# Slot budget and operand lifetime in the first gate/up pass: smaller staging tiles for scales and zero points, and when the transposed activations are given up

A Trainium2 kernel in Tile, reviewed for correctness before it was run.

## The reference

~~~python
import numpy as np
import jax
import jax.numpy as jnp
def _softmax(x, axis=-1):
    return jax.nn.softmax(x, axis=axis)
def _gelu(x):
    return jax.nn.gelu(x, approximate=True)
def _silu(x):
    return jax.nn.silu(x)
def _sigmoid(x):
    return jax.nn.sigmoid(x)
def _layernorm(x, axis=-1, eps=1e-05):
    m = jnp.mean(x, axis=axis, keepdims=True)
    v = jnp.var(x, axis=axis, keepdims=True)
    return (x - m) / jnp.sqrt(v + eps)
def _scatter_add(tgt, idx, src, axis=0):
    return tgt.at[idx].add(src)
def _segment_sum(src, seg, n):
    return jax.ops.segment_sum(src, seg, n)
kernel_name = 'mk_macaron_d1_jaxref_r4_fa7043'
def setup_inputs(seed: int=0):
    np.random.seed(seed)
    _w = jnp.asarray
    def _L0_attn_setup():
        import jax, jax.numpy as jnp
        import numpy as np
        N_STATE = 64
        SEQ_L = 1024
        BATCH, HCH = (16, 128)
        DT_MIN, DT_MAX = (0.001, 0.1)
        def _make_DPLR_HiPPO(N):
            P = np.sqrt(1 + 2 * np.arange(N))
            A = P[:, None] * P[None, :]
            A = np.tril(A) - np.diag(np.arange(N))
            nhippo = -A
            p = 0.5 * np.sqrt(2 * np.arange(1, N + 1) + 1.0)
            q = 2 * p
            S = nhippo + p[:, None] * q[None, :]
            Lambda, V = np.linalg.eig(S)
            Vc = V.conj().T
            p_t = Vc @ p
            q_t = Vc @ q.conj()
            return (Lambda, p_t, q_t, Vc)
        def _ri(z):
            return np.stack([z.real, z.imag], axis=-1).astype(np.float32)
        def _cplx(x_ri):
            return x_ri[..., 0] + 1j * x_ri[..., 1]
        def _s4_kernel(Lambda, p, q, B, Ct, step, L):
            Omega = jnp.exp(-2j * jnp.pi * (jnp.arange(L) / L))
            g = 2.0 / step * ((1.0 - Omega) / (1.0 + Omega))
            c = 2.0 / (1.0 + Omega)
            denom = g[:, None] - Lambda[None, :]
            cauchy = lambda v: (v[None, :] / denom).sum(-1)
            k00 = cauchy(Ct.conj() * B)
            k01 = cauchy(Ct.conj() * p)
            k10 = cauchy(q.conj() * B)
            k11 = cauchy(q.conj() * p)
            at_roots = c * (k00 - k01 * (1.0 / (1.0 + k11)) * k10)
            return jnp.fft.ifft(at_roots, L).real
        key = jax.random.key(seed)
        k_u, k_ct, k_b, k_d, k_ls = jax.random.split(key, 5)
        Lambda, p, q, Vc = _make_DPLR_HiPPO(N_STATE)
        u = jax.random.normal(k_u, (BATCH, HCH, SEQ_L), dtype=jnp.float32)
        Ct_ri = jax.random.normal(k_ct, (1, N_STATE, 2), dtype=jnp.float32) / np.sqrt(N_STATE)
        Bp = jax.random.normal(k_b, (N_STATE, 1), dtype=jnp.float32) / np.sqrt(N_STATE)
        D = jax.random.uniform(k_d, (1,), dtype=jnp.float32)
        log_step = jax.random.uniform(k_ls, (1,), dtype=jnp.float32, minval=np.log(DT_MIN), maxval=np.log(DT_MAX))
        return {'u': u, 'Lambda_ri': jnp.asarray(_ri(Lambda)), 'p_ri': jnp.asarray(_ri(p)), 'q_ri': jnp.asarray(_ri(q)), 'Vc_ri': jnp.asarray(_ri(Vc)), 'Ct_ri': Ct_ri, 'Bp': Bp, 'D': D, 'log_step': log_step}
    _L0_attn_in = _L0_attn_setup()
    def _L0_ffn_setup():
        import jax, jax.numpy as jnp
        import numpy as np
        HID = 1024
        INTER = 2752
        BITS = 4
        PACK = 8
        MAXQ = 15
        GROUP = 128
        def _dequant(qweight, scales, qzeros, g_idx):
            shifts = jnp.arange(PACK, dtype=jnp.uint32) * BITS
            qw = qweight.astype(jnp.uint32)
            w = (qw[:, None, :] >> shifts[None, :, None] & MAXQ).reshape(-1, qweight.shape[1])
            qz = qzeros.astype(jnp.uint32)
            z = ((qz[:, :, None] >> shifts[None, None, :] & MAXQ) + 1).reshape(qzeros.shape[0], -1)
            s = scales[g_idx]
            return (w.astype(scales.dtype) - z[g_idx].astype(scales.dtype)) * s
        key = jax.random.key(seed)
        ks = jax.random.split(key, 16)
        def qw(k, K, N):
            return jax.random.randint(k, (K // PACK, N), 0, 2147483647, dtype=jnp.int32)
        def qz(k, G, N):
            return jax.random.randint(k, (G, N // PACK), 0, 2147483647, dtype=jnp.int32)
        def sc(k, G, N):
            return jax.random.uniform(k, (G, N), jnp.float32, 0.001, 0.01)
        Gk = HID // GROUP
        Gd = INTER // GROUP
        return {'x': jax.random.normal(ks[0], (4, 512, HID), jnp.float32), 'gate_qweight': qw(ks[1], HID, INTER), 'gate_scales': sc(ks[2], Gk, INTER), 'gate_qzeros': qz(ks[3], Gk, INTER), 'gate_g_idx': (jnp.arange(HID) // GROUP).astype(jnp.int32), 'up_qweight': qw(ks[4], HID, INTER), 'up_scales': sc(ks[5], Gk, INTER), 'up_qzeros': qz(ks[6], Gk, INTER), 'up_g_idx': (jnp.arange(HID) // GROUP).astype(jnp.int32), 'down_qweight': qw(ks[7], INTER, HID), 'down_scales': sc(ks[8], Gd, HID), 'down_qzeros': qz(ks[9], Gd, HID), 'down_g_idx': (jnp.arange(INTER) // GROUP).astype(jnp.int32)}
    _L0_ffn_in = _L0_ffn_setup()
    _d = {'L0_attn_u': _L0_attn_in['u'], 'L0_attn_Lambda_ri': _L0_attn_in['Lambda_ri'], 'L0_attn_p_ri': _L0_attn_in['p_ri'], 'L0_attn_q_ri': _L0_attn_in['q_ri'], 'L0_attn_Vc_ri': _L0_attn_in['Vc_ri'], 'L0_attn_Ct_ri': _L0_attn_in['Ct_ri'], 'L0_attn_Bp': _L0_attn_in['Bp'], 'L0_attn_D': _L0_attn_in['D'], 'L0_attn_log_step': _L0_attn_in['log_step'], 'L0_ffn_gate_qweight': _L0_ffn_in['gate_qweight'], 'L0_ffn_gate_scales': _L0_ffn_in['gate_scales'], 'L0_ffn_gate_qzeros': _L0_ffn_in['gate_qzeros'], 'L0_ffn_gate_g_idx': _L0_ffn_in['gate_g_idx'], 'L0_ffn_up_qweight': _L0_ffn_in['up_qweight'], 'L0_ffn_up_scales': _L0_ffn_in['up_scales'], 'L0_ffn_up_qzeros': _L0_ffn_in['up_qzeros'], 'L0_ffn_up_g_idx': _L0_ffn_in['up_g_idx'], 'L0_ffn_down_qweight': _L0_ffn_in['down_qweight'], 'L0_ffn_down_scales': _L0_ffn_in['down_scales'], 'L0_ffn_down_qzeros': _L0_ffn_in['down_qzeros'], 'L0_ffn_down_g_idx': _L0_ffn_in['down_g_idx']}
    _x0 = _d['L0_attn_u']
    _d['L0_attn_u'] = jax.random.normal(jax.random.fold_in(jax.random.key(seed), 1), (2, 1024, 1024), dtype=_x0.dtype)
    del _x0
    return _d
def reference(L0_attn_u, L0_attn_Lambda_ri, L0_attn_p_ri, L0_attn_q_ri, L0_attn_Vc_ri, L0_attn_Ct_ri, L0_attn_Bp, L0_attn_D, L0_attn_log_step, L0_ffn_gate_qweight, L0_ffn_gate_scales, L0_ffn_gate_qzeros, L0_ffn_gate_g_idx, L0_ffn_up_qweight, L0_ffn_up_scales, L0_ffn_up_qzeros, L0_ffn_up_g_idx, L0_ffn_down_qweight, L0_ffn_down_scales, L0_ffn_down_qzeros, L0_ffn_down_g_idx):
    def _L0_attn_ref(u, Lambda_ri, p_ri, q_ri, Vc_ri, Ct_ri, Bp, D, log_step):
        import jax, jax.numpy as jnp
        import numpy as np
        N_STATE = 64
        SEQ_L = 1024
        BATCH, HCH = (16, 128)
        DT_MIN, DT_MAX = (0.001, 0.1)
        def _make_DPLR_HiPPO(N):
            P = np.sqrt(1 + 2 * np.arange(N))
            A = P[:, None] * P[None, :]
            A = np.tril(A) - np.diag(np.arange(N))
            nhippo = -A
            p = 0.5 * np.sqrt(2 * np.arange(1, N + 1) + 1.0)
            q = 2 * p
            S = nhippo + p[:, None] * q[None, :]
            Lambda, V = np.linalg.eig(S)
            Vc = V.conj().T
            p_t = Vc @ p
            q_t = Vc @ q.conj()
            return (Lambda, p_t, q_t, Vc)
        def _ri(z):
            return np.stack([z.real, z.imag], axis=-1).astype(np.float32)
        def _cplx(x_ri):
            return x_ri[..., 0] + 1j * x_ri[..., 1]
        def _s4_kernel(Lambda, p, q, B, Ct, step, L):
            Omega = jnp.exp(-2j * jnp.pi * (jnp.arange(L) / L))
            g = 2.0 / step * ((1.0 - Omega) / (1.0 + Omega))
            c = 2.0 / (1.0 + Omega)
            denom = g[:, None] - Lambda[None, :]
            cauchy = lambda v: (v[None, :] / denom).sum(-1)
            k00 = cauchy(Ct.conj() * B)
            k01 = cauchy(Ct.conj() * p)
            k10 = cauchy(q.conj() * B)
            k11 = cauchy(q.conj() * p)
            at_roots = c * (k00 - k01 * (1.0 / (1.0 + k11)) * k10)
            return jnp.fft.ifft(at_roots, L).real
        L = u.shape[-1]
        Lambda = _cplx(Lambda_ri)
        p = _cplx(p_ri)
        q = _cplx(q_ri)
        Vc = _cplx(Vc_ri)
        Ct = _cplx(Ct_ri).reshape(-1)
        B = (Vc @ Bp.astype(Vc.dtype)).reshape(-1)
        step = jnp.exp(log_step)[0]
        K = _s4_kernel(Lambda, p, q, B, Ct, step, L).astype(u.dtype)
        n = 2 * L
        y = jnp.fft.irfft(jnp.fft.rfft(u, n=n) * jnp.fft.rfft(K, n=n), n=n)[..., :L]
        return y + D[0] * u
    def _L0_ffn_ref(x, gate_qweight, gate_scales, gate_qzeros, gate_g_idx, up_qweight, up_scales, up_qzeros, up_g_idx, down_qweight, down_scales, down_qzeros, down_g_idx):
        import jax, jax.numpy as jnp
        import numpy as np
        HID = 1024
        INTER = 2752
        BITS = 4
        PACK = 8
        MAXQ = 15
        GROUP = 128
        def _dequant(qweight, scales, qzeros, g_idx):
            shifts = jnp.arange(PACK, dtype=jnp.uint32) * BITS
            qw = qweight.astype(jnp.uint32)
            w = (qw[:, None, :] >> shifts[None, :, None] & MAXQ).reshape(-1, qweight.shape[1])
            qz = qzeros.astype(jnp.uint32)
            z = ((qz[:, :, None] >> shifts[None, None, :] & MAXQ) + 1).reshape(qzeros.shape[0], -1)
            s = scales[g_idx]
            return (w.astype(scales.dtype) - z[g_idx].astype(scales.dtype)) * s
        Wg = _dequant(gate_qweight, gate_scales, gate_qzeros, gate_g_idx)
        Wu = _dequant(up_qweight, up_scales, up_qzeros, up_g_idx)
        Wd = _dequant(down_qweight, down_scales, down_qzeros, down_g_idx)
        xf = x.reshape(-1, x.shape[-1])
        h = jax.nn.silu(xf @ Wg) * (xf @ Wu)
        out = h @ Wd
        return out.reshape(x.shape[:-1] + (Wd.shape[1],))
    x = L0_attn_u
    x = x + 0.5 * _L0_ffn_ref(_layernorm(x, axis=-1), L0_ffn_gate_qweight, L0_ffn_gate_scales, L0_ffn_gate_qzeros, L0_ffn_gate_g_idx, L0_ffn_up_qweight, L0_ffn_up_scales, L0_ffn_up_qzeros, L0_ffn_up_g_idx, L0_ffn_down_qweight, L0_ffn_down_scales, L0_ffn_down_qzeros, L0_ffn_down_g_idx)
    x = x + _L0_attn_ref(_layernorm(x, axis=-1), L0_attn_Lambda_ri, L0_attn_p_ri, L0_attn_q_ri, L0_attn_Vc_ri, L0_attn_Ct_ri, L0_attn_Bp, L0_attn_D, L0_attn_log_step)
    x = x + 0.5 * _L0_ffn_ref(_layernorm(x, axis=-1), L0_ffn_gate_qweight, L0_ffn_gate_scales, L0_ffn_gate_qzeros, L0_ffn_gate_g_idx, L0_ffn_up_qweight, L0_ffn_up_scales, L0_ffn_up_qzeros, L0_ffn_up_g_idx, L0_ffn_down_qweight, L0_ffn_down_scales, L0_ffn_down_qzeros, L0_ffn_down_g_idx)
    return x
~~~

## The kernel before

This version deadlocked:

~~~text
DeadlockException: Deadlock detected!
Tile xTh_0_1_292 (needed by I-299, InstTensorCopy from kernel.py::173) is waiting for a slot of tag 'xT' of pool 'xT' (bufs=2); all of that tag's slots are held by xTh_0_1_254, xTl_0_1_255.
If the tiles on a line above must be live at the same time, raise bufs= for their tag or give some of them another tag.
  line 1110, in kernel: with _tile.TileContext(nc) as tc:
~~~

Parts that the change does not touch are left out, as marked.

~~~python
import math
from contextlib import ExitStack
import concourse.bass as bass
import concourse.tile as tile
from concourse import mybir
from concourse.masks import make_identity
from concourse._compat import with_exitstack
F32 = mybir.dt.float32
BF16 = mybir.dt.bfloat16
I32 = mybir.dt.int32
U8 = mybir.dt.uint8
F32R = mybir.dt.float32r
AF = mybir.ActivationFunctionType
ALU = mybir.AluOpType
AX = mybir.AxisListType
PSUM = bass.MemoryType.PSUM
DRAM = bass.MemoryType.DRAM
P = 128
HID = 1024
INTER = 2752
TOK = 2048
TB = 512
NT = TB // P
NC = HID // P
NF = (INTER + P - 1) // P
GK = 8
GD = 21
TW = 6
WIDE = INTER // P
HALF = INTER - WIDE * P
WAVES = [list(range(3 * w, 3 * w + 3)) for w in range(5)] + [[15, 16], [17, 18], [19, 20]]
STEPS = [(w, g) for w in range(len(WAVES)) for g in range(GK)]
NH = HID // 512
NST = 64
EPS = 1e-5
# ... lines 36 to 38 left out
ROUND = 12582912.0
# ... lines 40 to 73 left out
):
    nc = tc.nc
    def in_written_order(*engines):
        last = {}
        for ins in list(nc.cur_bb.bb.instructions):
            if ins.engine in engines:
                if ins.engine in last:
                    tc.add_manual_dep(
# ... lines 82 to 91 left out
    const = ctx.enter_context(tc.tile_pool(name="const", bufs=1))
    small = ctx.enter_context(tc.tile_pool(name="small", bufs=2))
    xpool = ctx.enter_context(tc.tile_pool(name="x", bufs=10))
    xtpool = ctx.enter_context(tc.tile_pool(name="xT", bufs=2))
    hpool = ctx.enter_context(tc.tile_pool(name="h", bufs=2 * NF))
    wpool = ctx.enter_context(tc.tile_pool(name="w", bufs=6))
    gpool = ctx.enter_context(tc.tile_pool(name="g", bufs=2))
    ypool = ctx.enter_context(tc.tile_pool(name="y", bufs=4))
    apool = ctx.enter_context(tc.tile_pool(name="acc", bufs=6, space=PSUM))
    ppool = ctx.enter_context(tc.tile_pool(name="ps", bufs=2, space=PSUM))
    dpool = ctx.enter_context(tc.tile_pool(name="dram", bufs=1, space=DRAM))
    def bank(name):
        return ppool.tile([P, 512], F32, tag="ps", name=name)
    def acc(name):
        return apool.tile([P, 512], F32, tag="acc", name=name)
    def t4(name):
        return xpool.tile([P, HID], F32, tag="x", name=name)
    def t2(name, dt=F32):
        return hpool.tile([P, 512], dt, tag="h", name=name)
    ident = const.tile([P, P], F32, tag="ident", name="ident")
    make_identity(nc, ident)
    row_t = const.tile([P, 1], F32, tag="row", name="row_t")
    shift_t = const.tile([P, 1], I32, tag="shift", name="shift_t")
    x = {}
    ln = {}
    def load_x(b, src):
        x[b] = []
        for t in range(NT):
            xt = t4(f"x_{b}_{t}")
            nc.sync.dma_start(xt, src[t])
            x[b].append(xt)
    def rows_of(dram, b):
        return [dram[bass.ds(b * TB + t * P, P), :] for t in range(NT)]
    def moments(b, k, then=None):
        name = f"{b}_{k}"
        stats = small.tile([P, NT, 2, 6], F32, tag="stats", name=f"stats_{name}")
        mv = small.tile([P, NT, 2], F32, tag="mv", name=f"mv_{name}")
# ... lines 129 to 134 left out
        ve = small.tile([P, NT], F32, tag="ve", name=f"ve_{name}")
        nc.vector.tensor_scalar(ve, mv[:, :, 1], EPS, None, ALU.add)
        r = small.tile([P, NT], F32, tag="r", name=f"r_{name}")
        half = small.tile([P, NT], I32, tag="half", name=f"half_{name}")
# ... lines 139 to 143 left out
    def deviations(b, k, sign=1.0):
        mv, ve, r = ln.pop(b)
        e = small.tile([P, NT], F32, tag="e", name=f"e_{b}_{k}")
        for three in (3.0, 12.0, 768.0):
# ... lines 148 to 150 left out
        nc.vector.tensor_scalar(r, r, -sign / 8192, None, ALU.mult)
        for t in range(NT):
            ln[b, t] = (mv[:, t, 0:1], r[:, t : t + 1], k)
    def normalized(b, t):
        m, r, k = ln[b, t]
        n = t4(f"xn_{b}_{k}_{t}")
        nc.vector.tensor_scalar(n, x[b][t], m, r, ALU.subtract, ALU.mult)
        return n
    def turned(n, half, name, bank=bank):
        ps = bank(name)
        for k in range(4):
            nc.tensor.transpose(ps[:, bass.ts(k, P)], n[:, bass.ts(4 * half + k, P)], ident)
        return ps.rearrange("p (c t) -> p c t", c=4)
    pieces = {}
    def turn(b, t, n, half, bank=bank):
        k = ln[b, t][2]
        if b not in pieces:
            pieces[b] = [
                xtpool.tile([P, NC, TB], F32R, tag="xT", name=f"xT{w}_{b}_{k}") for w in ("h", "l")
            ]
        hi, lo = (a[:, 4 * half : 4 * half + 4, bass.ts(t, P)] for a in pieces[b])
        ps = turned(n, half, f"pt_{b}_{k}_{t}_{half}", bank)
        nc.scalar.copy(hi, ps)
        nc.vector.tensor_tensor(lo, ps, hi.bitcast(F32), ALU.subtract)
    UNITS = 2 * WIDE + 1
    rat = const.tile([P, UNITS, GK], F32, tag="rat", name="rat")
    ratd = const.tile([P, NC, GD], F32, tag="ratd", name="ratd")
    s_gu = const.tile([P, UNITS, GK], F32, tag="s_gu", name="s_gu")
    s_dn = const.tile([P, NC, GD], F32, tag="s_dn", name="s_dn")
    z_dram = dpool.tile([2 * GK, INTER], BF16, tag="z", name="z_dram")
    zd_dram = dpool.tile([GD, HID], BF16, tag="zd", name="zd_dram")
    ok = const.tile([P, 8], F32, tag="ok", name="ok")
    flag = const.tile([1, 1], I32, tag="flag", name="flag")
    SEG = 8
    SEGD = 4
    def zero_points():
        n, nd = INTER // 8 // SEG, HID // 8 // SEGD
        z = t2("zq").bitcast(I32)[:, : n + nd]
        nc.gpsimd.memset(z, 0)
        for i, src in enumerate((gate_qz, up_qz)):
            own = slice(GK * SEG * i, GK * SEG * (i + 1))
            nc.scalar.dma_start(z[own, :n], src.rearrange("g (s n) -> (g s) n", s=SEG))
        nc.scalar.dma_start(z[: GD * SEGD, n:], down_qz.rearrange("g (s n) -> (g s) n", s=SEGD))
        zi = t4("zi").bitcast(I32)[:, : 8 * (n + nd)]
        for k in range(8):
            nc.vector.tensor_scalar(
                zi.rearrange("p (a k) -> p k a", k=8)[:, k, :],
                z,
                4 * k,
                15,
                ALU.logical_shift_right,
                ALU.bitwise_and,
            )
        tab = t2("ztab").bitcast(BF16)[:, : 8 * (n + nd)]
        nc.vector.tensor_scalar(tab, zi, 1.0, None, ALU.add)
        nc.scalar.dma_start(z_dram.rearrange("g (s n) -> (g s) n", s=SEG), tab[:, : 8 * n])
        nc.scalar.dma_start(
            zd_dram.rearrange("g (s n) -> (g s) n", s=SEGD), tab[: GD * SEGD, 8 * n :]
        )
    def inverse(inv, s, name):
        sq = t2(f"sq_{name}")[:, : s.shape[1]]
        nc.vector.tensor_tensor(sq, s, s, ALU.mult)
        nc.vector.scalar_tensor_tensor(inv, sq, 2.0**-60, s, ALU.is_lt, ALU.add)
        nc.vector.reciprocal(inv, inv)
    def scales(k0, k1, queue=nc.sync):
        n = k1 - k0
        row = t4(f"srow_{k0}")
        for m, src in enumerate((gate_s, up_s)):
            queue.dma_start(row[m * GK : (m + 1) * GK, : n * P], src[:, k0 * P : k1 * P])
        ps = bank(f"ps_s{k0}")
        u0, u1 = 2 * k0, 2 * k1
        for k in range(n):
            nc.tensor.transpose(
                ps[:, bass.ts(k, 2 * GK)], row[: 2 * GK, bass.ts(k, P)], ident[: 2 * GK, : 2 * GK]
            )
        if k1 == WIDE:
            row = t2("srow_half")
            for m, src in enumerate((gate_s, up_s)):
                queue.dma_start(row[:GK, m * HALF : (m + 1) * HALF], src[:, WIDE * P :])
            nc.tensor.transpose(ps[:, bass.ts(2 * n, GK)], row[:GK, :P], ident[:GK, :GK])
            u1 = UNITS
        s = s_gu[:, u0:u1]
        flat = lambda a: a.rearrange("p u g -> p (u g)")
        nc.vector.tensor_copy(flat(s), ps[:, : (u1 - u0) * GK])
        inv = t2(f"inv_{k0}")[:, : (u1 - u0) * GK]
        inverse(inv, flat(s), k0)
        own = rat[:, u0:u1]
        inv = inv.rearrange("p (u g) -> p u g", g=GK)
        nc.vector.tensor_tensor(own[:, :, : GK - 1], s[:, :, : GK - 1], inv[:, :, 1:], ALU.mult)
        nc.vector.tensor_copy(own[:, :, GK - 1 :], s[:, :, GK - 1 :])
    def scales_down():
        ps = bank("ps_d")
        for i in range(2):
            row = t2(f"drow_{i}")
            nc.sync.dma_start(row[:GD], down_s[:, bass.ts(i, 512)])
            for k in range(4):
                nc.tensor.transpose(
                    ps[:, bass.ts(4 * i + k, GD)], row[:GD, bass.ts(k, P)], ident[:GD, :GD]
                )
        n = NC * GD
        flat = s_dn.rearrange("p c g -> p (c g)")
        nc.vector.tensor_copy(flat, ps[:, :n])
        inv = t2("inv_d")[:, :n]
        inverse(inv, flat, "d")
        inv = inv.rearrange("p (c g) -> p c g", c=NC)
        nc.vector.tensor_tensor(
            ratd[:, :, : GD - 1], s_dn[:, :, : GD - 1], inv[:, :, 1:], ALU.mult
        )
        nc.vector.tensor_scalar(ratd[:, :, GD - 1 :], s_dn[:, :, GD - 1 :], 0.5, None, ALU.mult)
    def in_range(s, col):
        n = s.shape[1]
        sq = t2(f"rs_{col}")[:, :n]
        nc.vector.tensor_tensor(sq, s, s, ALU.mult)
        for k, (op, lim) in enumerate(((ALU.is_ge, 2.0**-60), (ALU.is_le, 2.0**60))):
            t = t2(f"rg_{col}_{k}")[:, :n]
            nc.vector.tensor_scalar(t, sq, lim, None, op)
            nc.vector.tensor_reduce(ok[:, col + k : col + k + 1], t, AX.X, ALU.min)
    def in_order():
        nc.gpsimd.memset(ok, 1.0)
        in_range(s_gu.rearrange("p u g -> p (u g)"), 0)
        in_range(s_dn.rearrange("p c g -> p (c g)"), 2)
        ix = t4("ix")
        for dst, src, o in ((row_t, c_row, HID - 2), (shift_t.bitcast(F32), c_shift.bitcast(F32), HID - 1)):
            nc.sync.dma_start(ix[:, o : o + 1], src)
            nc.gpsimd.tensor_copy(dst, ix[:, o : o + 1])
        raw = ix.bitcast(I32)[:32, : 3 * P].rearrange("p (i k) -> p i k", i=3)
        nc.gpsimd.memset(raw, GD - 1)
        for i, src in enumerate((gate_idx, up_idx)):
            nc.sync.dma_start(raw[:GK, i, :], src.rearrange("(g k) -> g k", k=P))
        full = INTER // P
        nc.sync.dma_start(raw[:full, 2, :], down_idx[: full * P].rearrange("(g k) -> g k", k=P))
        nc.sync.dma_start(raw[full : full + 1, 2, : INTER - full * P], down_idx[full * P :].unsqueeze(0))
        f = t4("ixf")[:32, : 3 * P].rearrange("p (i k) -> p i k", i=3)
        nc.vector.tensor_copy(f, raw)
        nc.vector.tensor_scalar(f, f, float(GD - 1), None, ALU.min)
        want = small.tile([32, 1], F32, tag="want", name="want")
        nc.vector.tensor_scalar(want, row_t[:32], float(GD - 1), None, ALU.min)
        nc.vector.tensor_scalar(f, f, want, None, ALU.is_equal)
        nc.vector.tensor_reduce(
            ok[:GK, 4:5], f[:GK, 0:2].rearrange("p i k -> p (i k)"), AX.X, ALU.min
        )
        nc.vector.tensor_reduce(ok[: full + 1, 5:6], f[: full + 1, 2], AX.X, ALU.min)
        all_ok = small.tile([P, 1], F32, tag="all_ok", name="all_ok")
        nc.vector.tensor_reduce(all_ok, ok[:, 0:6], AX.X, ALU.min)
        ps = bank("ps_ok")
        nc.tensor.matmul(ps[:1, :1], all_ok, ok[:, 6:7], start=True, stop=True)
        nc.vector.tensor_scalar(flag, ps[:1, :1], P - 0.5, None, ALU.is_lt)
    def units(w):
        got = [2 * f + i for i in range(2) for f in WAVES[w]]
        return got + [2 * WIDE] * (w == len(WAVES) - 1)
    width_of = lambda w: len(units(w)) * P
    w_q = [
        dpool.tile([HID, width_of(w)], F32, tag=f"wq{w}", name=f"wq{w}") for w in range(len(WAVES))
    ]
    wd_q = [dpool.tile([INTER, 512], F32, tag=f"wdq{a}", name=f"wdq{a}") for a in range(NH)]
    def columns(w):
        f0, f1 = WAVES[w][0], WAVES[w][-1] + 1
        got = [(i, f0 * P, f1 * P) for i in range(2)]
        if w == len(WAVES) - 1:
            got += [(i, WIDE * P, INTER) for i in range(2)]
        o = 0
        for i, lo, hi in got:
            yield slice(o, o + hi - lo), i, lo, hi
            o += hi - lo
    first_tile = wpool.tile([P, width_of(0)], F32R, tag="w", name="w_0_0")
    packed = {}
    NIBBLES = 0x0F0F0F0F
    def fetch(w):
        raw = t4(f"raw_{w}").bitcast(I32)[:, : width_of(w)]
        for own, i, lo, hi in columns(w):
            nc.sync.dma_start(raw[:, own], (gate_qw, up_qw)[i][:, lo:hi])
        packed[w] = [raw, None]
    def fetch_zeros(w):
        z = t4(f"z_{w}").bitcast(BF16)[:, : width_of(w)]
        for own, i, lo, hi in columns(w):
            src = z_dram[GK * i : GK * i + GK, lo:hi]
            nc.sync.dma_start(z[:, own], src.unsqueeze(1).to_broadcast([GK, 16, hi - lo]))
        packed[w][1] = z
    def bytes_of(raw, even):
        nc.vector.tensor_scalar(even, raw, NIBBLES, None, ALU.bitwise_and)
        nc.vector.tensor_scalar(raw, raw, 4, NIBBLES, ALU.logical_shift_right, ALU.bitwise_and)
        view = lambda a: a.bitcast(U8).rearrange("p (n k) -> p k n", k=4)
        return view(even), view(raw)
    def split(w):
        raw = packed[w][0]
        even = t4(f"even_{w}").bitcast(I32)[:, : width_of(w)]
        packed[w][0] = bytes_of(raw, even)
    def dequantize(w, j):
        parts, z = packed[w]
        q = wpool.tile([P, width_of(w)], F32R, tag="w", name=f"q_{w}_{j}")
        src = parts[j % 2][:, j // 2, :]
        nc.vector.tensor_tensor(q, src, z, ALU.subtract)
        dst = w_q[w].rearrange("(r j) n -> j r n", j=8)[j]
        nc.sync.dma_start(dst, q.bitcast(F32))
        if w == 0:
            nc.sync.dma_start(first_tile[j:P:8].bitcast(F32), q[: P // 8].bitcast(F32))
        if j == 7:
            packed.pop(w)
    def fetch_down(a, rt):
        n = min(P, INTER // 8 - rt * P)
        cs = bass.ts(a, 512)
        both = t4(f"rawd_{a}_{rt}").bitcast(I32)[:n].rearrange("p (i n) -> p i n", i=2)
        nc.sync.dma_start(both[:, 0], down_qw[rt * P : rt * P + n, cs])
        z = t4(f"zd_{a}_{rt}").bitcast(BF16)[:n, :512]
        g0 = 8 * rt
        full = min(8, GD - g0)
        src = zd_dram[g0 : g0 + full, cs]
        nc.sync.dma_start(z[: 16 * full], src.unsqueeze(1).to_broadcast([full, 16, 512]))
        if n > 16 * full:
            rest = n - 16 * full
            nc.sync.dma_start(z[16 * full :], zd_dram[GD - 1 : GD, cs].to_broadcast([rest, 512]))
        packed[a, rt] = (both, z)
    def split_down(a, rt):
        both, z = packed[a, rt]
        packed[a, rt] = (bytes_of(both[:, 0], both[:, 1]), z)
    def dequantize_down(a, rt, j):
        parts, z = packed[a, rt]
        n = z.shape[0]
        q = wpool.tile([P, 512], F32R, tag="w", name=f"qd_{a}_{rt}_{j}")[:n]
        nc.vector.tensor_tensor(q, parts[j % 2][:, j // 2, :], z, ALU.subtract)
        rows = wd_q[a][8 * P * rt : 8 * P * rt + 8 * n]
        nc.sync.dma_start(rows.rearrange("(r j) n -> j r n", j=8)[j], q.bitcast(F32))
        if j == 7:
            packed.pop((a, rt))
    def first_weights(up, dn, at):
        for w in range(1, len(WAVES)):
            s0 = 8 * w - 12
            at(up, max(0, s0 - 3), lambda w=w: (fetch(w), fetch_zeros(w)))
            at(up, max(0, s0 - 1), lambda w=w: split(w))
            for j in range(8):
                s = s0 + j if w > 1 else (1, 2, 3, 3, 4, 4, 5, 5)[j]
                at(up, s, lambda w=w, j=j: dequantize(w, j))
        s0 = len(STEPS) - 12
        when = lambda n: (up, s0 + n) if n < 12 else (dn, (5 * (n - 12)) // 6)
        for n in range(6 * 8):
            k, j = divmod(n, 8)
            a, rt = divmod(k, 3)
            if j == 0:
                at(*when(max(0, n - 3)), lambda a=a, rt=rt: fetch_down(a, rt))
                at(*when(max(0, n - 1)), lambda a=a, rt=rt: split_down(a, rt))
            at(*when(n), lambda a=a, rt=rt, j=j: dequantize_down(a, rt, j))
    AHEAD = 3
    def load_w(j, s):
        if j == s == 0:
            return first_tile
        w, g = STEPS[s]
        t = wpool.tile([P, width_of(w)], F32R, tag="w", name=f"w_{j}_{s}")
        nc.sync.dma_start(t.bitcast(F32), w_q[w][bass.ts(g, P), :])
        return t
    def load_down(j, a, f):
        t = wpool.tile([P, 512], F32R, tag="w", name=f"wd_{j}_{a}_{f}")
        m = width(f)
        for o in range(0, P, m):
            nc.sync.dma_start(t[o : o + m].bitcast(F32), wd_q[a][f * P : f * P + m, :])
        return t
    h = {}
    def scaled(on_act, dst, src, sc):
        if on_act:
            nc.scalar.activation(dst, src, AF.Copy, scale=sc)
        else:
            nc.vector.tensor_tensor(dst, src, sc.to_broadcast([P, TB]), ALU.mult)
    def gate_up(j, b, hooks):
        hi, lo = pieces.pop(b)
        ps = {}
        ready = {s: load_w(j, s) for s in range(AHEAD)}
        for s, (wi, g) in enumerate(STEPS):
            if s + AHEAD < len(STEPS):
                ready[s + AHEAD] = load_w(j, s + AHEAD)
            for hook in hooks.get(s, ()):
                hook()
            w = ready.pop(s)
            fs = WAVES[wi]
            n = len(fs)
            order = [(2 * f + i, i * n + u) for u, f in enumerate(fs) for i in range(2)]
            if wi == len(WAVES) - 1:
                order.append((2 * WIDE, 2 * n))
            for pos, (unit, col) in enumerate(order):
                if g == 0:
                    ps[unit] = acc(f"pg_{j}_{unit}")
                p = ps[unit]
                for k, part in enumerate((lo, hi)):
                    nc.tensor.matmul(
                        p,
                        w[:, bass.ts(col, P)],
                        part[:, g, :],
                        start=(g == 0 and k == 0),
                        stop=(g == GK - 1 and k == 1),
                        skip_group_check=True,
                    )
                if g < GK - 1:
                    on_act = unit % 2 == 0 or (j == 0 and pos == 1 and g % 4 < 3)
                    if unit == 2 * WIDE:
                        on_act = g % 2 == 0
                    scaled(on_act, p, p, rat[:, unit, g : g + 1])
                elif unit == 2 * WIDE:
                    gated_half(j, ps.pop(unit))
                elif unit % 2:
                    gated(j, unit // 2, ps.pop(unit - 1), ps.pop(unit))
    def gated(j, f, pg, pu):
        g = gpool.tile([P, TB], F32, tag="g", name=f"g_{j}_{f}")
        nc.scalar.activation(g, pg, AF.Silu, scale=rat[:, 2 * f, GK - 1 :])
        hf = gpool.tile([P, TB], F32, tag="hf", name=f"hf_{j}_{f}")
        last = rat[:, 2 * f + 1, GK - 1 :]
        nc.vector.scalar_tensor_tensor(hf, pu, last, g, ALU.mult, ALU.mult)
        hi = hpool.tile([P, TB], F32R, tag="h", name=f"hh_{j}_{f}")
        nc.gpsimd.tensor_copy(hi, hf)
        lo = hpool.tile([P, TB], F32R, tag="h", name=f"hl_{j}_{f}")
        nc.gpsimd.tensor_tensor(lo, hf, hi.bitcast(F32), ALU.subtract)
        h[f] = (hi, lo)
    def gated_half(j, p):
        last = rat[:, 2 * WIDE, GK - 1 :]
        low, high = slice(0, HALF), slice(HALF, P)
        g = gpool.tile([P, TB], F32, tag="g", name=f"g_{j}_half")
        nc.scalar.activation(g[high], p[low], AF.Silu, scale=last[low])
        hf = gpool.tile([P, TB], F32, tag="hf", name=f"hf_{j}_half")
        nc.vector.scalar_tensor_tensor(hf[high], p[high], last[high], g[high], ALU.mult, ALU.mult)
        both = hpool.tile([P, TB], F32R, tag="h", name=f"hb_{j}")
        nc.vector.tensor_copy(both[high], hf[high])
        nc.vector.tensor_tensor(both[low], hf[high], both[high].bitcast(F32), ALU.subtract)
        h[WIDE] = (both,)
    yT = {}
    def down(j, b, hooks):
        steps = [(a, f) for a in range(NH) for f in range(NF)]
        ready = {d: load_down(j, *steps[d]) for d in range(AHEAD)}
        for d, (a, f) in enumerate(steps):
            if d + AHEAD < len(steps):
                ready[d + AHEAD] = load_down(j, *steps[d + AHEAD])
            for hook in hooks.get(d, ()):
                hook()
            w = ready.pop(d)
            if f == 0:
                ps = [acc(f"po_{j}_{a}_{c}") for c in range(4)]
            for c in range(4):
                for k, part in enumerate(reversed(h[f])):
                    nc.tensor.matmul(
                        ps[c],
                        w[:, bass.ts(c, P)],
                        part,
                        start=(f == 0 and k == 0),
                        stop=(f == NF - 1),
                        skip_group_check=True,
                    )
                on_act = c % 2 == 0 or (j == 0 and c == 1 and f % 4 < 3)
                if f < GD - 1:
                    scaled(on_act, ps[c], ps[c], ratd[:, 4 * a + c, f : f + 1])
                elif f == NF - 1:
                    y = ypool.tile([P, TB], F32, tag="y", name=f"y_{j}_{a}_{c}")
                    scaled(on_act, y, ps[c], ratd[:, 4 * a + c, GD - 1 :])
                    yT[a, c] = y
        h.clear()
    def back(b, a, t):
        ps = bank(f"pb_{b}_{a}_{t}")
        for c in range(4):
            nc.tensor.transpose(ps[:, bass.ts(c, P)], yT[a, c][:, bass.ts(t, P)], ident)
        part = x[b][t][:, bass.ts(a, 512)]
        nc.vector.tensor_tensor(part, part, ps, ALU.add)
    toeplitz = const.tile([P, HID], F32, tag="toeplitz", name="toeplitz")
    k_dram = dpool.tile([1, P - 1 + HID], F32, tag="k", name="k_dram")
    s4 = {}
    def s4_poles():
        vc = t4("s4_vc").rearrange("p (c m) -> p c m", c=8)
        free = vc[:, 4:8, :].rearrange("p c m -> p (c m)")
        used = [0]
        def tiny(n=1, dt=F32):
            used[0] += n
# ... lines 516 to 525 left out
        nc.sync.dma_start(ls, log_step.partition_broadcast(P))
        rows = [t4("s4_sin"), t4("s4_cos")]
        for i in range(2):
            nc.sync.dma_start(rows[i], c_rows[i].partition_broadcast(P))
# ... lines 530 to 548 left out
        nc.vector.tensor_scalar(neg, vec[:, 0, :], -1.0, None, ALU.mult)
        dr = t4("s4_dr")
        nc.scalar.activation(dr, cs, AF.Copy, scale=neg[:, 0:1])
        di = sn
# ... lines 553 to 558 left out
        yield
        sq = t4("s4_sq")
        nc.vector.tensor_tensor(sq, di, di, ALU.mult)
        yield
# ... lines 563 to 599 left out
    def s4_roots():
        ps = bank("s4_sums")
        for c in range(NC):
# ... lines 603 to 608 left out
            )
        work = t4("s4_work")
        used = [0]
        def tiny(n):
# ... lines 613 to 660 left out
    def s4_response():
        tables = [t4("s4_tc"), t4("s4_ts")]
        for i in range(2):
            nc.sync.dma_start(tables[i], c_dft[:, i, :])
        ps = bank("s4_k")
        for r in range(8):
            for i in range(2):
# ... lines 668 to 673 left out
                )
        k = t4("s4_response")
        d, none = k[:1, 8:9], k[:1, P : 2 * P - 1]
        nc.sync.dma_start(d, dskip.unsqueeze(0))
# ... lines 678 to 683 left out
    def s4_toeplitz():
        both = [t4("s4_rows"), t4("s4_turn")]
        rows, turn = both[0], both[1][:, :P]
        nc.gpsimd.memset(turn, 0.0)
# ... lines 688 to 698 left out
        for i in range(NH):
# ... lines 700 to 702 left out
            if i:
                nc.vector.tensor_copy(dst, ps)
            else:
                nc.scalar.copy(dst, ps)
    def s4_tables():
# ... lines 708 to 714 left out
    def convolve(b, t, lhsT, name):
        for nh in range(2):
# ... lines 717 to 719 left out
            for c in range(last + 1):
                lo = max(P * c, 512 * nh)
                nc.tensor.matmul(
                    ps[:, lo - 512 * nh :],
                    lhsT(c),
                    toeplitz[:, lo - P * c : end - P * c],
                    start=(c == 0),
                    stop=(c == last),
# ... lines 728 to 730 left out
    def turn_whole(n, name):
        s = t4(name).rearrange("p (c t) -> p c t", c=NC)
        for half in range(2):
            ps = turned(n, half, f"{name}_{half}")
            dst = s[:, 4 * half : 4 * half + 4, :]
            if half:
                nc.vector.tensor_copy(dst, ps)
            else:
                nc.scalar.copy(dst, ps)
        return s
    def general():
        w_f = [
            dpool.tile([P, 2, NC, width(f)], F32, tag=f"wf{f}", name=f"wf{f}") for f in range(NF)
        ]
        wd_f = [dpool.tile([width(f), HID], F32, tag=f"wdf{f}", name=f"wdf{f}") for f in range(NF)]
        def one_hot(dst, idx_dram, n, groups, packed, name):
            raw = t4(f"ix_{name}")
            i = raw[:, :n].bitcast(I32)
            nc.sync.dma_start(i, idx_dram.partition_broadcast(P))
            f = t4(f"if_{name}")[:, :n]
            nc.vector.tensor_copy(f, i)
            neg = raw[:, :n]
# ... lines 753 to 759 left out
        def gather_table(dst, s_dram, z_dram, groups, n, name):
            s = t4(f"s_{name}")[:, :n]
            nc.gpsimd.memset(s, 0.0)
            for k in range(3):
                nc.sync.dma_start(s[32 * k : 32 * k + groups, :], s_dram)
            z = small.tile([P, P], I32, tag="z", name=f"z_{name}")[96:P, : n // 8]
# ... lines 766 to 774 left out
            for k in range(1, 3):
                for lo in range(k, 3):
                    rows = slice(32 * lo, 32 * lo + 32)
                    nc.vector.tensor_tensor(s[rows, :], s[rows, :], dst[rows, :], ALU.subtract)
                    nc.vector.tensor_copy(dst[rows, :], s[rows, :])
        def table(s_dram, z_dram, groups, n, name):
            tab = t2(f"tab_{name}").bitcast(BF16)
            gather_table(tab[:, :n], s_dram, z_dram, groups, n, name)
            return tab
        def weights(part, lhsT_of, rhs_of, n, parts, name):
            view = lambda ps: ps[: part.shape[0], : n * parts]
            for what, rows, op in (("z", slice(96, P), ALU.subtract), ("s", slice(0, 96), ALU.mult)):
                ps = bank(f"p{what}_{name}")
                for k in range(parts):
# ... lines 789 to 795 left out
                    )
                src = part.bitcast(I32) if what == "z" else part
                nc.vector.tensor_tensor(part, src, view(ps), op)
        oh = []
        for i, ix in enumerate((gate_idx, up_idx)):
            o = t2(f"oh_{i}").bitcast(BF16)
            one_hot(o, ix, HID, GK, True, f"{i}")
            oh.append(o)
        for f in range(NF):
# ... lines 805 to 813 left out
            for i, src in enumerate((gate_qw, up_qw)):
                qw = t2(f"qw_{f}_{i}").bitcast(I32)[:, :m]
                nc.sync.dma_start(qw, src[:, f * P : f * P + m])
                for a in range(2):
                    w = t2(f"w1_{f}_{i}_{a}")[:, : 4 * m]
                    for j in range(4):
                        nc.vector.tensor_scalar(
# ... lines 821 to 840 left out
        for c0 in range(0, INTER, HID):
            n = min(HID, INTER - c0)
            o = t2(f"ohd_{c0}").bitcast(BF16)
            one_hot(o[:, :n], down_idx[c0 : c0 + n], n, GD, False, f"d{c0}")
            ohd.append(o)
        for f in range(NF):
            m = width(f)
            wd = t4(f"wd1_{f}")
            wi = wd.bitcast(I32)[:m]
            for k in range(8):
# ... lines 851 to 872 left out
        def feed_forward(b, k):
            moments(b, k)
            deviations(b, k)
            xt = [t2(f"xt_{b}_{k}_{c}") for c in range(NC)]
            for t in range(NT):
                packed_rows(normalized(b, t), t, xt, f"pp_{b}_{k}")
            hs = []
            for f in range(NF):
                m = width(f)
                got = []
                for i in range(2):
                    ps = acc(f"pf_{b}_{k}_{f}_{i}")
                    for a in range(2):
                        w = t2(f"wl_{b}_{k}_{f}_{i}_{a}").rearrange("p (j n) -> p j n", j=4)
                        w = w[:, :, :m]
                        nc.sync.dma_start(w, w_f[f][:, i, 4 * a : 4 * a + 4, :])
# ... lines 889 to 894 left out
                g = gpool.tile([P, TB], F32, tag="g", name=f"gf_{b}_{k}_{f}")
                nc.scalar.activation(g[:m], got[0][:m], AF.Silu)
                hf = t2(f"hf_{b}_{k}_{f}")
                nc.vector.tensor_tensor(hf[:m], g[:m], got[1][:m], ALU.mult)
                hs.append(hf)
            for t0 in range(0, NT, 2):
                ps = {(t, nh): acc(f"pd_{b}_{k}_{t}_{nh}") for t in (t0, t0 + 1) for nh in range(2)}
                for f in range(NF):
                    m = width(f)
                    wd = t4(f"wdl_{b}_{k}_{t0}_{f}")
                    nc.sync.dma_start(wd[:m], wd_f[f])
                    for (t, nh), p in ps.items():
# ... lines 907 to 918 left out
        for b in range(TOK // TB):
# ... lines 920 to 927 left out
            for t, dst in enumerate(rows_of(out, b)):
                nc.sync.dma_start(dst, x[b][t])
            x.pop(b)
    x_dram = [dpool.tile([P, HID], F32, tag=f"xs{t}", name=f"xs{t}") for t in range(TOK // P)]
    saved = lambda b: x_dram[b * NT : (b + 1) * NT]
    JOBS = [(0, 1), (1, 1), (0, 3), (1, 3), (2, 1), (3, 1), (2, 3), (3, 3)]
    def fast():
        for j, (b, k) in enumerate(JOBS):
            prev = JOBS[j - 1] if j else None
            after = JOBS[j + 1] if j + 1 < len(JOBS) else None
            up, dn = {}, {}
            def at(hooks, s, f):
                hooks.setdefault(s, []).append(f)
            if prev:
# ... lines 942 to 944 left out
                if pk == 1:
                    late = 30 if j == 1 else 0
                    at(up, 4, lambda: moments(pb, 2))
                    at(up, 5, lambda: deviations(pb, 2))
# ... lines 949 to 951 left out
                    def swap(t):
                        s4x[t] = turn_whole(s4n.pop(t), f"st_{pb}_{t}")
                    def conv(t):
                        s = s4x.pop(t)
                        convolve(pb, t, lambda c: s[:, c, :], f"{pb}_{t}")
                    for t in range(NT):
# ... lines 958 to 965 left out
                    at(up, late + 28, save)
                else:
                    def store():
                        for t, dst in enumerate(rows_of(out, pb)):
                            nc.sync.dma_start(dst, x[pb][t])
                        x.pop(pb)
                    at(up, 4, store)
            if j == 0:
                for s, k0, k1 in ((2, 3, 11), (12, 11, 19), (20, 19, WIDE)):
                    at(up, s, lambda k0=k0, k1=k1: scales(k0, k1))
                at(up, 28, scales_down)
                for t in range(NT):
# ... lines 978 to 985 left out
            if after:
                ab, ak = after
                if ak == 1:
                    at(up, 55 if j == 0 else 6, lambda: load_x(ab, rows_of(u, ab)))
                    stage, o = (dn, 0) if j == 0 else (up, 44)
                    at(stage, o, lambda: moments(ab, 1))
                    at(stage, o + 1, lambda: deviations(ab, 1))
                an = {}
                def anorm(t):
                    an[t] = normalized(ab, t)
                o = 3 if j == 0 else 0
                for t in range(NT):
                    at(dn, o + 1 + 4 * t, lambda t=t: anorm(t))
                    at(dn, o + 2 + 4 * t, lambda t=t: turn(ab, t, an[t], 0))
                    at(dn, o + 4 + 4 * t, lambda t=t: turn(ab, t, an[t], 1))
            at(dn, 21, lambda: load_x(b, rows_of(u, b) if k == 1 else saved(b)))
            for t in range(NT):
                at(dn, NF + 5 + 4 * t, lambda t=t: back(b, 0, t))
# ... lines 1004 to 1009 left out
    zero_points()
    x[0] = [t4(f"x_0_{t}") for t in range(NT)]
    for t, src in enumerate(rows_of(u, 0)):
        nc.sync.dma_start(x[0][t], src)
# ... lines 1014 to 1017 left out
    def less_mean(t, m):
        n = t4(f"xn_0_1_{t}")
        nc.scalar.activation(n, x[0][t], AF.Identity, bias=m, scale=-1.0)
        first.append(n)
# ... lines 1022 to 1034 left out
    in_written_order(mybir.EngineType.Activation)
    x.pop(0)
    fast()
    in_written_order(mybir.EngineType.DVE)
# ... lines 1039 to 1042 left out
_INS = [
# ... lines 1044 to 1065 left out
_OUTS = [((2, 1024, 1024), "float32")]
def _constants():
    import numpy as _np
    L = HID
# ... lines 1070 to 1089 left out
def kernel(**inputs):
# ... lines 1091 to 1099 left out
    for name, a in given.items():
        arrays[f"in_{name}_dram"] = a
        args.append(
            nc.dram_tensor(
# ... lines 1104 to 1106 left out
    for i, (shape, dtype) in enumerate(_OUTS):
        dt = _mybir.dt.from_np(_np.dtype(dtype))
        args.append(nc.dram_tensor(f"out_{i}_dram", shape, dt, kind="ExternalOutput").ap())
# ... lines 1110 to 1115 left out
~~~

## The change

The first feed-forward job starts its gate/up matmuls while the second half of the transposed, normalized activations is still being produced by hooks inside the step loop. The pair of `xT` tiles therefore stays registered in `pieces` until the loop ends, so those hooks write into the existing pair. The short scale rows and the zero-point tiles move from the ten-slot `x` tag to the `h` tag, which is nearly empty early in the first job. This leaves `x` slots for the four normalized tiles and the two weight waves in preparation.

~~~diff
--- before.py
+++ after.py
@@ -213,9 +213,9 @@
         nc.vector.scalar_tensor_tensor(inv, sq, 2.0**-60, s, ALU.is_lt, ALU.add)
         nc.vector.reciprocal(inv, inv)
     def scales(k0, k1, queue=nc.sync):
         n = k1 - k0
-        row = t4(f"srow_{k0}")
+        row = t4(f"srow_{k0}") if n > 4 else t2(f"srow_{k0}")
         for m, src in enumerate((gate_s, up_s)):
             queue.dma_start(row[m * GK : (m + 1) * GK, : n * P], src[:, k0 * P : k1 * P])
         ps = bank(f"ps_s{k0}")
         u0, u1 = 2 * k0, 2 * k1
@@ -320,9 +320,9 @@
         for own, i, lo, hi in columns(w):
             nc.sync.dma_start(raw[:, own], (gate_qw, up_qw)[i][:, lo:hi])
         packed[w] = [raw, None]
     def fetch_zeros(w):
-        z = t4(f"z_{w}").bitcast(BF16)[:, : width_of(w)]
+        z = t2(f"z_{w}").bitcast(BF16)[:, : width_of(w)]
         for own, i, lo, hi in columns(w):
             src = z_dram[GK * i : GK * i + GK, lo:hi]
             nc.sync.dma_start(z[:, own], src.unsqueeze(1).to_broadcast([GK, 16, hi - lo]))
         packed[w][1] = z
@@ -409,9 +409,9 @@
             nc.scalar.activation(dst, src, AF.Copy, scale=sc)
         else:
             nc.vector.tensor_tensor(dst, src, sc.to_broadcast([P, TB]), ALU.mult)
     def gate_up(j, b, hooks):
-        hi, lo = pieces.pop(b)
+        hi, lo = pieces[b]
         ps = {}
         ready = {s: load_w(j, s) for s in range(AHEAD)}
         for s, (wi, g) in enumerate(STEPS):
             if s + AHEAD < len(STEPS):
@@ -445,8 +445,9 @@
                 elif unit == 2 * WIDE:
                     gated_half(j, ps.pop(unit))
                 elif unit % 2:
                     gated(j, unit // 2, ps.pop(unit - 1), ps.pop(unit))
+        pieces.pop(b)
     def gated(j, f, pg, pu):
         g = gpool.tile([P, TB], F32, tag="g", name=f"g_{j}_{f}")
         nc.scalar.activation(g, pg, AF.Silu, scale=rat[:, 2 * f, GK - 1 :])
         hf = gpool.tile([P, TB], F32, tag="hf", name=f"hf_{j}_{f}")
~~~

## The check

The check is the build for the chip, then a run in the instruction-level simulator with its race detector on. The run must end, and the outputs must be finite and agree with the reference within bounds. The ways it can end:

A. it passes
B. a data race: two accesses to the same memory (SBUF, PSUM or DRAM) that nothing orders, a PSUM bank conflict among them
C. a semaphore race: a wait that different increments can meet, or an increment or clear that is not ordered with a wait and can change what the wait sees
D. deadlock or hang: instructions wait on each other for ever, whether the build finds the cycle, the simulator stops, or the run times out
E. NaN or inf turns up in an output or on the way
F. wrong values: finite, but they differ from the reference by more than the check allows
G. a read of memory that was never written or still holds another tile's data, or an access out of bounds
H. the build refuses the kernel: no space, an operand or instruction that the hardware rules do not allow, or a check of the builder such as low-precision accumulation
I. the chip stops the program with an error

## The review, before the run

**xT (2 slots).** The old failure is explained by the code. `pieces.pop(b)` ran before the hooks, so a `turn(0, …)` hook found `b not in pieces` and asked for a second pair. With `hi, lo = pieces[b]` and the pop after the loop, hooks reuse the pair. Later turns sit in `dn`, after the pop, and consecutive `JOBS` never share `b`. Safe.

**x (10 slots).** In straight code, outside a block such as `tc.If`, if the written order fits the slots, the build can always advance, because a tag's slots are granted in that order and the manual dependencies follow it too.
- Prologue: `x_0` 4, `xn` 4, `raw_0`, `even_0` make at most 10. `z_0` and `srow_0` now lie elsewhere.
- Job 0, steps 0 to 3: `xn` 4, `raw_1`, `even_1`, `raw_2`, then either `srow_3` or `even_2`, giving 8.
- Steps 57 to 59: two down blocks (4) plus `x_1` (4), giving 8.
- `dn` 7 and 8: 8. `dn` 21: two blocks plus four reloaded rows, 8.

Safe where visible. The S4 temporaries are left out and untouched.

**h (44 slots).** `z_7` lives from step 41 to 51, when 34 `h` tiles exist. The peak of 43 comes after it is freed. Safe.

**Shapes.** `t2` holds 512 fp32 or 1024 bf16. `srow` needs 3·128 = 384 or 256 columns, and `z` needs at most 768 bf16. Safe.

**PSUM.** Six `acc` for six units, with two `ps` used transiently. Safe if the hidden hooks use `bank`.

**w (6 slots).** Four loaded steps plus one `q` make five. Safe.

**DRAM weights of job 0.** Tile orders a DMA read against the writes that precede it in the code; it cannot make a read wait for a later write. So each `w_q[w]` must be written before its `load_w`.
- The loop first issues `ready[s + AHEAD] = load_w(j, s + AHEAD)` and only then runs `for hook in hooks.get(s, ())`.
- For `w > 1`, the last `dequantize` is at step 8w−5 and the first load at 8w−3. For `w = 2` that is 11 against 13. Safe.
- The down blocks finish at up 59 and `dn` 2, 9, 15, 22, 29. Their first loads come at the start of `down` and at `d` = 5, 13, 19, 27, 35. Safe.
- For `w = 1` the steps are `(1, 2, 3, 3, 4, 4, 5, 5)[j]`, so j = 6 and j = 7 run in the hooks of step 5. `AHEAD` is 3 and `STEPS[8]` is `(1, 0)`, so its load is also issued at step 5, before those hooks.

That load reads `w_q[1][bass.ts(0, P), :]`, rows 0 to 127. `dequantize` writes rows 8r+j through `"(r j) n -> j r n"`. Rows 6, 7, 14, 15, … are 32 of the 128 rows loaded, and nothing has written them.

The later writes become write-after-read followers of the load, so the ordering is enforced in the wrong direction and the race detector has nothing to report. No earlier data lies there. Those rows hold the simulator's NaN fill.

If no check stopped it at the load, the weight tile `w_0_8` would carry NaN on 32 contraction partitions into every matmul of wave 1, g = 0. All six accumulators would then become NaN, then `h[3]` to `h[5]`, then every output of the down projection for block 0.

The build cannot see this. The previous version stopped at build time, so this schedule was never simulated. Moving j = 6 and 7 to step 4, or running the hooks before the load, would close it.

**Least trust:** the wave 1 tuple in `first_weights` against the load-before-hook order in `gate_up`. What remains uncertain is whether the check reports the NaN or the unwritten read, and whether left-out code stops the build first.

Chances: A 0.12, B 0.02, C 0.01, D 0.13, E 0.42, F 0.06, G 0.21, H 0.02, I 0.01.

Forecast: E.

## The result

The version produced NaN or inf.

~~~text
NonfiniteError: wq1_103 has 24576 nan elements, 25%
~~~

## The repair

A later version passed the same check. Against the failing version:

~~~diff
--- before.py
+++ after.py
@@ -372,19 +372,19 @@
         nc.sync.dma_start(rows.rearrange("(r j) n -> j r n", j=8)[j], q.bitcast(F32))
         if j == 7:
             packed.pop((a, rt))
     def first_weights(up, dn, at):
         for w in range(1, len(WAVES)):
             s0 = 8 * w - 12
             at(up, max(0, s0 - 3), lambda w=w: (fetch(w), fetch_zeros(w)))
             at(up, max(0, s0 - 1), lambda w=w: split(w))
             for j in range(8):
-                s = s0 + j if w > 1 else (1, 2, 3, 3, 4, 4, 5, 5)[j]
+                s = s0 + j if w > 1 else (1, 2, 2, 3, 3, 3, 4, 4)[j]
                 at(up, s, lambda w=w, j=j: dequantize(w, j))
         s0 = len(STEPS) - 12
         when = lambda n: (up, s0 + n) if n < 12 else (dn, (5 * (n - 12)) // 6)
         for n in range(6 * 8):
             k, j = divmod(n, 8)
             a, rt = divmod(k, 3)
             if j == 0:
                 at(*when(max(0, n - 3)), lambda a=a, rt=rt: fetch_down(a, rt))
                 at(*when(max(0, n - 1)), lambda a=a, rt=rt: split_down(a, rt))
~~~

## Why

**The fault.** In job 0 the wave 1 gate/up weights are loaded from DRAM before the code has written all of the rows it loads.

Two places produce this together. In `gate_up` the prefetch comes first in each trip, and the hooks come after it:
- `ready[s + AHEAD] = load_w(j, s + AHEAD)`
- `for hook in hooks.get(s, ()):`

In `first_weights` the wave 1 hooks are placed by `(1, 2, 3, 3, 4, 4, 5, 5)[j]`, so `dequantize(1, 6)` and `dequantize(1, 7)` are hooks of step 5.

`STEPS` has `GK` = 8 entries per wave, so `STEPS[8]` is `(1, 0)`. With `AHEAD = 3` its load is issued at s = 5. In code order, trip 5 therefore loads group 0 of wave 1 and then dequantizes j = 6 and j = 7. Tile orders a read only against writes that stand before it in the code, so those two writes become followers of the load.

**The arithmetic of the message.** `load_w` reads `w_q[w][bass.ts(g, P), :]` with g = 0, which is rows 0 to 127. `width_of(1)` is 6 units of 128, or 768 columns, so the load covers 128 × 768 = 98304 elements.

`dequantize` stores through `"(r j) n -> j r n"` with `j=8`, so j picks every eighth row. The two missing values of j leave 2 × 16 = 32 rows unwritten, and 32 × 768 = 24576. That is 25% of the load, which is what "wq1_103 has 24576 nan elements, 25%" reports. Of the whole 1024-row tensor it would be about 3%, so the percentage fits one 128-row read. Group 1 is loaded at s = 6, after all eight writes in code order, so the load of group 0 is the only one affected.

**How it surfaced.** The change under review does not touch these lines. The version before it stopped with a deadlock over `xT`, so its simulated behaviour was never seen. With the `xT` deadlock gone, the run got as far as this read.

**The repair.** The tuple becomes `(1, 2, 2, 3, 3, 3, 4, 4)`. Now j = 6 and j = 7 are hooks of step 4. They stand before the step 5 load in the code, so the load is ordered after the writes. This cures the ordering and does not merely silence the check.

The edits that matter are the last two entries, 5 to 4. Moving j = 2 to step 2 and j = 4 and j = 5 to step 3 is not needed for the ordering, since steps 3 and 4 already precede step 5. Those moves leave no step with more than three wave 1 dequantizes. Moving only j = 6 and j = 7 to step 4 would put four there (not run).

**Not settled.** The message does not name the instruction that met the NaN. The row count and percentage identify the load by arithmetic, not by name.

## On a chip

Yes, by the code: the load is ordered before the two stores, so 32 of its 128 rows would hold whatever the DRAM scratch held before, and wave 1 would be computed with those weights. The DMA skill page "DMA: Bandwidth & Descriptors" gives the completion semaphore as the ordering a kernel author has between dependent DMAs, and here the order that is enforced runs the wrong way. What those bytes would be on a chip is shown by nothing here.

## The review in hindsight

The forecast was right, and so was the cause. The deciding step was to compare, wave by wave, the last step that writes `w_q[w]` with the first step that loads it. For w > 1 it found 8w−5 against 8w−3. For `w = 1` it read the tuple by hand and found both at step 5.

At a tie, the order inside a trip decides. The review had already noted that the load line stands above the hook line. It also counted 32 of 128 rows, which is exactly the 25% in the message, and both of the cures it offered put the two writes before the load in the code. The repair is the first of them, with extra spreading; the second was not run.

It went further than the run shows in one place. It followed the NaN through the matmuls of wave 1 to "every output of the down projection for block 0". The tool's message names only `wq1`, so that spread was not observed. Its statement that the race detector would have nothing to report is not contradicted by the result, but the run ended at the NaN.

## What to carry to other kernels

When a prefetch loop reads scratch that hooks of the same loop write, list for each buffer the last trip that writes it and the first trip that issues its load. Where the two trips are equal, look at which statement comes first in the body. Automatic ordering follows code order, so a load placed ahead of its producer is kept ahead of it, and a race detector may have nothing to report. Recheck the whole schedule after clearing a build-time deadlock, because nothing behind it has been simulated yet.
